# A change to a kernel

A Trainium2 kernel in Tile for eight cores. Each change is traced through the code before it is run; then its result is given, and at the end why.

## The inputs

From the reference program:

~~~python
kernel_name = 'mk_xattn_ffn_d1_seqx_r2_6088c4'
~~~

The reference program's inputs, by name, type and shape, before any split over the cores:

~~~text
x: bfloat16 [2, 2048, 512]
ctx_1024: bfloat16 [2, 128, 512]
mask_Bx1xSxS2_fk0: bfloat16 [2, 1, 2048, 128]
L0_xattn_wq_w: bfloat16 [512, 512]
L0_xattn_wq_b: bfloat16 [512]
L0_xattn_wk_w: bfloat16 [512, 512]
L0_xattn_wk_b: bfloat16 [512]
L0_xattn_wv_w: bfloat16 [512, 512]
L0_xattn_wv_b: bfloat16 [512]
L0_xattn_wo_w: bfloat16 [512, 512]
L0_xattn_wo_b: bfloat16 [512]
L0_ffn_w_freq_real: bfloat16 [512, 512]
L0_ffn_w_freq_imag: bfloat16 [512, 512]
L0_ffn_bias: bfloat16 [512]
~~~

## The kernel

This version passes the check below.

~~~python
import numpy as np
import concourse.bass as bass
import concourse.tile as tile
from concourse import mybir
from concourse.kernels.custom_comms.operand import get_peer_info
from concourse.libnrt import PhysicalAddress, logical_to_physical_core_id
from concourse.masks import make_identity
BF = mybir.dt.bfloat16
F32 = mybir.dt.float32
ACT = mybir.ActivationFunctionType
ALU = mybir.AluOpType
ENG = mybir.EngineType
D = 512
H = 16
HD = 32
ROWS = 512
KEYS = 128
N_CORES = 8
TINY = 1e-33
SAFE = 60.0
WARM = 8
LOADS = (
    "x0", "cs", "x1", "x23", "wq", "bqk", "wk", "wr", "ms", "wv", "bo", "wi", "ft", "bf", "wo", "gt",
)
EPS = 1e-5
def input_shard_spec():
    rows = ("core_b", "hbm")
    return {
        "x": ("core_a", rows, None),
        "ctx_1024": ("core_a", None, None),
        "mask_Bx1xSxS2_fk0": ("core_a", None, rows, None),
    }
def _bf16(a):
    import jax.numpy as jnp
    return np.asarray(jnp.asarray(a.astype(np.float32)).astype(jnp.bfloat16))
def _tables():
    k = np.arange(D)
    ang = 2.0 * np.pi * ((k[:, None] * k[None, :]) % D) / D
    C, S = np.cos(ang), np.sin(ang)
    f = np.zeros((4, 128, 2, 2, 192))
    g = np.zeros((2, 128, 4, 512))
    for nb in range(4):
        for par in range(2):
            n = slice(nb * 128 + par, nb * 128 + 128, 2)
            t = np.concatenate([S[:256, n], C[:256, n], -S[:256, n]], axis=1)
            f[nb, :, :, par] = t.reshape(2, 128, 192).transpose(1, 0, 2)
    for jh in range(2):
        j = slice(jh * 256, jh * 256 + 256)
        t = np.concatenate([C[:, j], -S[:, j]], axis=1) / D
        g[jh] = t.reshape(4, 128, 512).transpose(1, 0, 2)
    return _bf16(f), _bf16(g)
ORDER = [
    "st0:DVE", "st1:DVE", "rs0", "xh0:DVE", "xt0", "st2:DVE", "st3:DVE", "pb", "ct", "pbe:DVE",
    "rs1", "xe0:ACT", "q0", "rs2", "xh2:DVE", "q0e:DVE", "xh1:Pool", "xt2", "cte:ACT", "rs3",
    "xe2:DVE", "xh3:Pool", "xt1", "xe1:ACT", "fr0:Pool", "qq0:DVE", "k", "q1", "ke:DVE", "fr1:DVE",
    "s0", "mt", "kq:ACT", "q1e:DVE", "mte:DVE", "kn", "knm", "qq1:Pool", "s1", "e0", "nz0",
    "pa0:Pool", "e1", "xt3", "xe3:ACT", "v", "nz1", "ve:ACT", "pc0:DVE", "s2", "e2", "pb0:DVE",
    "fi1:Pool", "fi0:DVE", "q3", "q3e:ACT", "nz2", "s3", "q2", "e3", "pb1:DVE", "pc1:Pool",
    "pa1:DVE", "nz3", "q2e:ACT", "pc2:Pool", "pc3:Pool", "pv0", "qq3:ACT", "pa2:Pool", "u00", "u01",
    "pb2:DVE", "s4", "rc0", "xb1:Pool", "pv1", "qq2:ACT", "pb3:DVE", "nt0", "s5", "rc1", "pa3:DVE",
    "u10", "u11", "e4", "pv3", "e5", "nt1", "nz4", "ue0:ACT", "xb0:Pool", "pv2", "ue1:ACT", "s6",
    "a0", "nz5", "ae0:ACT", "pc5:Pool", "xb2:Pool", "rc3", "qn", "mb:DVE", "pa4:DVE", "qnm", "e6",
    "m", "rc2", "me:ACT", "ga", "pb4:Pool", "b0", "bd", "nt2", "nt3", "pc4:DVE", "pb5:Pool", "a1",
    "ae1:ACT", "x10", "fl", "s7", "c0", "b1", "ce0:ACT", "fle", "mo0", "e7", "pv4", "nm0", "nz6",
    "ag", "pa5:Pool", "vl", "x11", "xf0:Pool", "rc4", "sq0", "pa6:Pool", "pc6:Pool", "pv5",
    "pb6:Pool", "c1", "nt4", "rc5", "nt5", "nz7", "ce1:ACT", "l20", "if", "a2", "pc7:Pool",
    "pa7:DVE", "d0", "r20", "y00", "pb7:DVE", "ae2:ACT", "b2", "y01", "z01", "mo1", "nm1", "sq1",
    "i01", "x12", "pv6", "rc6", "nt6", "pv7", "c2", "ce2:ACT", "l21", "z00", "rc7", "xf1:Pool",
    "xb3:Pool", "r21", "d1", "nt7", "y10", "a3", "ae3:ACT", "i00", "mo2", "y11", "xf2:DVE", "b3",
    "nm2", "x13", "z10", "d2", "sq2", "o01", "l22", "z11", "r22", "o00", "i10", "i11", "o10", "y20",
    "z20", "o11", "i20", "y21", "c3", "ce3:ACT", "z21", "i21", "mo3", "o20", "o21", "d3",
    "xf3:Pool", "nm3", "sq3", "l23", "r23", "y30", "z30", "i30", "y31", "z31", "i31", "o30", "o31",
]
class Plan:
    def __init__(self):
        self.t = {}
    def add(self, name, eng, dur, deps=(), emit=None, at=None, take=None, give=(), alt=None):
        assert name not in self.t, name
        self.t[name] = dict(
            name=name, eng=eng, dur=dur, deps=list(deps), emit=emit, at=at, take=take,
            give=list(give), alt=alt,
        )
    def order(self):
        assert {e.split(":")[0] for e in ORDER} == set(self.t)
        return ORDER
def kernel(tc, ins, outs):
    nc = tc.nc
    x = ins["x"][:, :, :][0].rearrange("(p t) d -> p t d", t=4)
    ctx = ins["ctx_1024"][:, :, :][0]
    mask = ins["mask_Bx1xSxS2_fk0"][:, :, :, :][0, 0].rearrange("(p t) k -> p t k", t=4)
    out = outs[0][:, :, :].rearrange("b s d -> (b s) d")
    ftab_np, gtab_np = _tables()
    ftab = nc.inline_tensor(ftab_np, name="ftab")
    gtab = nc.inline_tensor(gtab_np, name="gtab")
    def wview(name):
        return ins[name][:, :].rearrange("(kb p) d -> p kb d", p=128)
    with (
        tc.tile_pool(name="const", bufs=1) as cp,
        tc.tile_pool(name="work", bufs=2) as wp,
        tc.tile_pool(name="small", bufs=4) as sp,
        tc.tile_pool(name="redo", bufs=1) as rp,
        tc.tile_pool(name="psc", bufs=2, space=bass.MemoryType.PSUM) as psc,
        tc.tile_pool(name="pctx", bufs=2, space=bass.MemoryType.PSUM) as pctx,
        tc.tile_pool(name="pgen", bufs=2, space=bass.MemoryType.PSUM) as pgen,
        tc.manual_schedule(
            engines={ENG.PE, ENG.Activation, ENG.DVE, ENG.Pool, ENG.SP}
        ),
    ):
        xs = cp.tile([128, 4, D], BF, name="xs")
        cs = cp.tile([128, D], BF, name="cs")
        bqk = cp.tile([8, 128], BF, name="bqk")
        wk = cp.tile([128, 4, D], BF, name="wk")
        wq = cp.tile([128, 4, D], BF, name="wq")
        ms = cp.tile([128, 4, KEYS], BF, name="ms")
        wv = cp.tile([128, 4, D], BF, name="wv")
        bv = cp.tile([1, D], BF, name="bv")
        wr = cp.tile([128, 4, D], BF, name="wr")
        wi = cp.tile([128, 4, D], BF, name="wi")
        bo = cp.tile([128, D], BF, name="bo")
        bf = cp.tile([128, D], BF, name="bf")
        ft = cp.tile([128, 2, 2, 192], BF, name="ft")
        gt = cp.tile([128, 4, 512], BF, name="gt")
        wo = cp.tile([128, 4, D], BF, name="wo")
        nc.scalar.preload_act_table_set("natural_log_exp_and_others")
        def load_freq(t, name):
            w = wview(name)
            nc.gpsimd.memset(t[0:1, 0], 0.0)
            nc.sync.dma_start(t[1:128, 0], w[1:128, 0])
            nc.sync.dma_start(t[:, 1:4], w[:, 1:4])
        pid = []
        def load(name):
            if name in ("x0", "x1"):
                t = int(name[1])
                nc.sync.dma_start(xs[:, t], x[:, t])
            elif name == "wq":
                nc.sync.dma_start(wq[:], wview("L0_xattn_wq_w"))
            elif name == "cs":
                nc.sync.dma_start(cs[:], ctx[:, :])
            elif name == "x23":
                nc.sync.dma_start(xs[:, 2:4], x[:, 2:4])
            elif name == "bqk":
                nc.sync.dma_start(bqk[0:4, :], ins["L0_xattn_wq_b"][:].rearrange("(a b) -> a b", b=128))
                nc.sync.dma_start(bqk[4:8, :], ins["L0_xattn_wk_b"][:].rearrange("(a b) -> a b", b=128))
            elif name == "wk":
                nc.sync.dma_start(wk[:], wview("L0_xattn_wk_w"))
            elif name == "ms":
                nc.sync.dma_start(ms[:], mask)
            elif name == "wv":
                nc.sync.dma_start(bv[:], ins["L0_xattn_wv_b"][:].rearrange("(a b) -> a b", a=1))
                nc.sync.dma_start(wv[:], wview("L0_xattn_wv_w"))
            elif name == "wr":
                load_freq(wr, "L0_ffn_w_freq_real")
            elif name == "wi":
                load_freq(wi, "L0_ffn_w_freq_imag")
            elif name == "ft":
                pid.append(nc.sync.partition_id())
                tab = ftab[:, :, :, :, :][bass.ds(pid[0] // 2, 1)]
                nc.sync.dma_start(ft[:], tab.rearrange("a p k r n -> (a p) k r n"))
            elif name == "gt":
                tab = gtab[:, :, :, :][bass.ds(pid[0] % 2, 1)]
                nc.sync.dma_start(gt[:], tab.rearrange("a p k n -> (a p) k n"))
            elif name == "bo":
                nc.sync.dma_start(bo[:], ins["L0_xattn_wo_b"][:].partition_broadcast(128))
            elif name == "bf":
                nc.sync.dma_start(bf[:], ins["L0_ffn_bias"][:].partition_broadcast(128))
            elif name == "wo":
                nc.sync.dma_start(wo[:], wview("L0_xattn_wo_w"))
        for name in LOADS:
            load(name)
        tiny = cp.tile([128, 128], BF, name="tiny")
        nc.vector.memset(tiny[:], TINY)
        epst = cp.tile([128, 1], F32, name="epst")
        nc.vector.memset(epst[:], EPS)
        mean_w = cp.tile([128, 1], BF, name="mean_w")
        nc.vector.memset(mean_w[:], -1.0 / D)
        one = cp.tile([1, 128], BF, name="one")
        nc.vector.memset(one[:], 1.0)
        va = cp.tile([128, H, HD + 1], BF, name="va")
        nc.vector.memset(va[:], 1.0)
        heads = cp.tile([128, 4, 128], BF, name="heads")
        nc.gpsimd.memset(heads[:], 0.0)
        for blk in range(4):
            for g in range(4):
                nc.gpsimd.memset(heads[g * 32 : g * 32 + 32, blk, blk * 4 + g : 128 : 16], 1.0)
        ones = cp.tile([128, 128], BF, name="ones")
        nc.vector.memset(ones[:], 1.0)
        ident = cp.tile([128, 128], BF, name="ident")
        make_identity(nc, ident[:])
        def keep_warm(n):
            w = psc.tile([128, 512], F32, name="warm", tag="sps")
            for _ in range(n):
                nc.tensor.matmul(
                    w[:], tiny[:], va[:].rearrange("p h d -> p (h d)")[:, 0:512],
                    start=True, stop=True,
                )
        def transposes(src, pool=pgen, tag="gen"):
            pt = pool.tile([128, len(src), 128], BF, name="pt", tag=tag)
            for i, s in enumerate(src):
                nc.tensor.transpose(pt[:, i], s, ident[:])
            return pt
        def blocks(ap):
            return [ap[:, i * 128 : (i + 1) * 128] for i in range(4)]
        def phys(logical):
            return PhysicalAddress.from_phys(logical_to_physical_core_id(logical))
        def engines(src, dst):
            return bin(get_peer_info(src, dst).peer_dma_mask).count("1")
        def sb(name, shape, dtype=BF):
            return cp.tile(shape, dtype, name=name)
        bT = sb("bT", [128, 8], F32)
        cT = sb("cT", [128, 4, KEYS])
        xh = sb("xh", [128, 4, D])
        xT = sb("xT", [128, 4, ROWS])
        qT = sb("qT", [128, 4, ROWS])
        kT = sb("kT", [128, 4, KEYS])
        mT = sb("mT", [128, 4, 128])
        xb = sb("xb", [128, 4, D], F32)
        ctl = sb("ctl", [128, 4, D])
        x1 = sb("x1", [128, 4, D])
        x1b = sb("x1b", [128, 4, D], F32)
        ys = {(t, h): sb(f"ys{t}{h}", [128, 2, D // 2]) for t in range(4) for h in range(2)}
        sdr = sb("sdr", [128, 2, 2, D])
        sdi = sb("sdi", [128, 2, 2, D])
        uT = sb("uT", [128, 4, 256])
        msl = sb("msl", [128, 256])
        qq = sb("qq", [128, 4, ROWS])
        kk = sb("kk", [128, 4, KEYS])
        mb = sb("mb", [128, 4, KEYS])
        peak = sb("peak", [128, 4], F32)
        unsafe = sb("unsafe", [128, 128])
        flag = sb("flag", [1, 2], F32)
        flag_i = sb("flag_i", [1, 1], mybir.dt.int32)
        mall = sb("mall", [128, N_CORES, 256])
        rx = sb("rx", [128, 4, 2, N_CORES - 1, D // 2])
        P = Plan()
        ps, tl = {}, {}
        def small(name):
            tl[name] = sp.tile([128, 1], F32, name=name, tag=name.rstrip("0123456789"))
            return tl[name]
        def copy_out(dst, src):
            def emit(eng):
                if eng == "ACT":
                    nc.scalar.copy(dst(), src())
                else:
                    nc.vector.tensor_copy(dst(), src())
            return emit
        def evac(name, src, dst, dep=None, act=478, dve=331, view=lambda ap: ap, first="ACT"):
            d = {"ACT": act, "DVE": dve}
            P.add(
                name, first, d[first], [dep or src],
                copy_out(dst, lambda: view(ps[src][:])), give=[src], alt=d,
            )
        def transpose_piece(name, src, pool=pgen, tag="gen"):
            def emit():
                ps[name] = transposes(src(), pool, tag)
            return emit
        P.add("ct", "PE", 430, emit=transpose_piece("ct", lambda: blocks(cs)), at="cs", take="gen")
        evac("cte", "ct", lambda: cT[:])
        def emit():
            ps["pb"] = pctx.tile([128, 8], BF, name="pb", tag="cps")
            nc.tensor.transpose(ps["pb"][:], bqk[:], ident[0:8, 0:8])
        P.add("pb", "PE", 60, emit=emit, at="bqk", take="cps")
        evac("pbe", "pb", lambda: bT[:], act=58, dve=70)
        def emit():
            ps["k"] = pgen.tile([128, 4, KEYS], F32, name="kps", tag="gen")
            for d in range(4):
                for k in range(4):
                    nc.tensor.matmul(
                        ps["k"][:, d], wk[:, k, d * 128 : (d + 1) * 128], cT[:, k],
                        start=(k == 0), stop=(k == 3),
                    )
        P.add("k", "PE", 986, ["cte"], emit, at="wk", take="gen")
        def add_bias(dst, src, b0, n, width):
            nc.vector.tensor_tensor(
                dst, src, bT[:, b0 : b0 + n].unsqueeze(2).broadcast_to([128, n, width]), ALU.add
            )
        def bias_evac(name, src, dst, b0, n, width, first):
            def emit(eng):
                if eng == "DVE":
                    add_bias(dst, ps[src][:], b0, n, width)
                else:
                    for i in range(n):
                        nc.scalar.activation(
                            dst[:, i], ps[src][:, i], ACT.Identity, bias=bT[:, b0 + i : b0 + i + 1]
                        )
            d = {"DVE": 602, "ACT": n * (144 + int(width * 0.833))}
            P.add(name, first, d[first], [src, "pbe"], emit, give=[src], alt=d)
        bias_evac("ke", "k", kT[:], 4, 4, KEYS, "DVE")
        def emit():
            ps["v"] = pgen.tile([128, D], F32, name="vps", tag="gen")
            for k in range(4):
                nc.tensor.matmul(ps["v"][:], cT[:, k], wv[:, k], start=(k == 0), stop=False)
            nc.tensor.matmul(ps["v"][:], one[:], bv[:], start=False, stop=True)
        P.add("v", "PE", 1310, ["cte"], emit, at="wv", take="gen")
        evac(
            "ve", "v", lambda: va[:, :, 0:HD], dve=602,
            view=lambda ap: ap.rearrange("p (h d) -> p h d", h=H),
        )
        P.add(
            "mt", "PE", 264, emit=transpose_piece("mt", lambda: [ms[:, t] for t in range(4)], pctx, "cps"),
            at="ms", take="cps",
        )
        evac("mte", "mt", lambda: mT[:])
        for t in range(4):
            def emit(eng, t=t):
                mv = tl["mv", t] = sp.tile([128, 2], F32, name="mv", tag="mv")
                if eng == "DVE":
                    st = sp.tile([128, 6], F32, name="st", tag="st")
                    nc.vector.bn_stats(st[:], xs[:, t])
                    nc.vector.bn_aggr(mv[:], st[:])
                else:
                    junk = wp.tile([128, D], BF, name="junk")
                    nc.scalar.activation(
                        junk[:], xs[:, t], ACT.Identity, scale=1.0 / D, accum_out=mv[:, 0:1]
                    )
                    shift = sp.tile([128, 1], F32, name="shift", tag="shift")
                    nc.scalar.mul(shift[:], mv[:, 0:1], -(D**-0.5))
                    nc.scalar.activation(
                        junk[:], xs[:, t], ACT.Square, scale=D**-0.5, bias=shift[:],
                        accum_out=mv[:, 1:2],
                    )
            P.add(
                f"st{t}", "DVE", 810, emit=emit, at=("x0", "x1", "x23", "x23")[t],
                alt={"DVE": 810, "ACT": 1750},
            )
            def emit(t=t):
                nc.scalar.activation(small(f"lnx{t}")[:], tl["mv", t][:, 1:2], ACT.Ln, bias=epst[:])
                nc.scalar.activation(small(f"rsx{t}")[:], tl[f"lnx{t}"][:], ACT.Exp, scale=-0.5)
            P.add(f"rs{t}", "ACT", 430, [f"st{t}"], emit)
            def emit(eng, t=t):
                (nc.vector if eng == "DVE" else nc.gpsimd).tensor_scalar(
                    xh[:, t], xs[:, t], tl["mv", t][:, 0:1], tl[f"rsx{t}"][:], ALU.subtract, ALU.mult
                )
            P.add(f"xh{t}", "DVE", 323, [f"rs{t}"], emit, alt={"DVE": 323, "Pool": 2043})
            P.add(
                f"xt{t}", "PE", 264, [f"xh{t}"],
                transpose_piece(f"xt{t}", lambda t=t: blocks(xh[:, t]), pctx, "cps"), take="cps",
            )
            evac(f"xe{t}", f"xt{t}", lambda t=t: xT[:, :, t * 128 : (t + 1) * 128])
        def q_piece(name, r0, n, blks):
            def emit():
                ps[name] = pgen.tile([128, len(blks), n], F32, name="qps", tag="gen")
                for i, db in enumerate(blks):
                    for k in range(4):
                        nc.tensor.matmul(
                            ps[name][:, i], wq[:, k, db * 128 : (db + 1) * 128], xT[:, k, r0 : r0 + n],
                            start=(k == 0), stop=(k == 3),
                        )
            P.add(
                name, "PE", 1050, [f"xe{t}" for t in range(r0 // 128, (r0 + n) // 128)], emit,
                at="wq", take="gen",
            )
        q_piece("q0", 0, 128, range(4))
        bias_evac("q0e", "q0", qT[:, :, 0:128], 0, 4, 128, "DVE")
        q_piece("q1", 128, 128, range(4))
        bias_evac("q1e", "q1", qT[:, :, 128:256], 0, 4, 128, "DVE")
        q_piece("q2", 256, 256, range(0, 2))
        bias_evac("q2e", "q2", qT[:, 0:2, 256:512], 0, 2, 256, "ACT")
        q_piece("q3", 256, 256, range(2, 4))
        bias_evac("q3e", "q3", qT[:, 2:4, 256:512], 2, 2, 256, "ACT")
        for t in range(4):
            P.add(
                f"xb{t}", "Pool", 1105, [], at="bo",
                emit=lambda eng, t=t: (nc.vector if eng == "DVE" else nc.gpsimd).tensor_tensor(
                    xb[:, t], xs[:, t], bo[:], ALU.add
                ),
                alt={"Pool": 1105, "DVE": 602},
            )
        for nm, w, sd in (("r", wr, sdr), ("i", wi, sdi)):
            for par, op in enumerate((ALU.add, ALU.subtract)):
                P.add(
                    f"f{nm}{par}", "DVE", 602, [], at="w" + nm,
                    emit=lambda eng, w=w, sd=sd, par=par, op=op: (
                        nc.vector if eng == "DVE" else nc.gpsimd
                    ).tensor_tensor(sd[:, par], w[:, 0:2], w[:, 2:4], op),
                    alt={"DVE": 602, "Pool": 2170},
                )
        for op in range(2):
            for o in range(2):
                def emit(op=op, o=o):
                    if o == 0:
                        ps[f"u{op}0"] = pgen.tile([128, 2, 2, 64, 2], F32, name="ups", tag="gen")
                    c = op * 2 + o
                    ob = slice(c * 128, (c + 1) * 128)
                    for par in range(2):
                        dst = ps[f"u{op}0"][:, o, :, :, par]
                        for k in range(2):
                            nc.tensor.matmul(
                                dst, sdr[:, par, k, ob], ft[:, k, par, 64:192],
                                start=(k == 0), stop=False,
                            )
                        for k in range(2):
                            nc.tensor.matmul(
                                dst, sdi[:, par, k, ob], ft[:, k, par, 0:128],
                                start=False, stop=(k == 1),
                            )
                deps = ["fr0", "fr1", "fi0", "fi1"] if o == 0 else [f"u{op}0"]
                P.add(
                    f"u{op}{o}", "PE", 470, deps, emit, at="ft", take="gen" if o == 0 else None
                )
            evac(
                f"ue{op}", f"u{op}0", lambda op=op: uT[:, op * 2 : op * 2 + 2], dep=f"u{op}1", dve=602,
                view=lambda ap: ap.rearrange("p o c n r -> p o (c n r)"),
            )
        def emit():
            ps["m"] = pgen.tile([128, 256], F32, name="mps", tag="gen")
            for o in range(4):
                nc.tensor.matmul(ps["m"][:], uT[:, o, 0:128], gt[:, o, 0:256], start=(o == 0), stop=False)
                nc.tensor.matmul(ps["m"][:], uT[:, o, 128:256], gt[:, o, 256:512], start=False, stop=(o == 3))
        P.add("m", "PE", 1048, ["ue0", "ue1"], emit, at="gt", take="gen")
        evac("me", "m", lambda: msl[:], act=264, dve=335)
        cc_of = []
        def emit():
            cc = cc_of[0]
            for arm in tc.SwitchCoreId([ENG.Pool], n=128):
                rank = arm.logical % N_CORES
                base = arm.logical - rank
                nrecv = 0
                for off in range(1, N_CORES):
                    to = phys(base + (rank + off) % N_CORES)
                    peer = get_peer_info(arm.pa, to)
                    cc.remote_dma(
                        mall[:, rank], msl[:], remote_sem=cc.sems[0],
                        pid=peer.peer_pid, routing_id=peer.peer_routing_id,
                        dma_engine_mask=peer.peer_dma_mask, local_sem=cc.sems[1],
                    )
                    nrecv += engines(to, arm.pa)
                nc.gpsimd.tensor_copy(mall[:, rank], msl[:])
                cc.wait_inc(cc.sems[0], nrecv, acquire=[mall[:]])
        P.add("ga", "Pool", 1000, ["me"], emit)
        P.add("ag", "AG", 3500, ["ga"])
        def square(name, src, dst, dep, n):
            def emit(eng):
                if eng == "ACT":
                    nc.scalar.activation(dst(), src(), ACT.Square)
                else:
                    e = nc.vector if eng == "DVE" else nc.gpsimd
                    e.tensor_tensor(dst(), src(), src(), ALU.mult)
            P.add(name, "Pool", 1105, [dep], emit, alt={"Pool": 1105, "ACT": 569, "DVE": 335})
        square("kq", lambda: kT[:], lambda: kk[:], "ke", 512)
        square("qq0", lambda: qT[:, :, 0:128], lambda: qq[:, :, 0:128], "q0e", 512)
        square("qq1", lambda: qT[:, :, 128:256], lambda: qq[:, :, 128:256], "q1e", 512)
        square("qq2", lambda: qT[:, 0:2, 256:512], lambda: qq[:, 0:2, 256:512], "q2e", 512)
        square("qq3", lambda: qT[:, 2:4, 256:512], lambda: qq[:, 2:4, 256:512], "q3e", 512)
        def norms(name, src, n, deps, dur, col):
            def emit():
                ps[name] = pgen.tile([128, n], F32, name="nps", tag="gen")
                for k in range(4):
                    nc.tensor.matmul(
                        ps[name][:], heads[:, k], src[:, k],
                        start=(k == 0), stop=(k == 3),
                    )
            P.add(name, "PE", dur, deps, emit, take="gen")
            def emit():
                nc.vector.tensor_reduce(
                    peak[:, col : col + 1], ps[name][:], mybir.AxisListType.X, ALU.max
                )
            P.add(name + "m", "DVE", 70 + int(n * 1.04), [name], emit, give=[name])
        norms("kn", kk, KEYS, ["kq"], 230, 0)
        norms("qn", qq, ROWS, [f"qq{i}" for i in range(4)], 870, 1)
        def emit(eng):
            if eng == "DVE":
                nc.vector.scalar_tensor_tensor(
                    mb[:], ms[:], 0.0, ms[:], ALU.not_equal, ALU.not_equal
                )
            else:
                nc.gpsimd.tensor_scalar(mb[:], ms[:], 0.0, 1.0, ALU.is_equal, ALU.subtract)
                nc.gpsimd.tensor_tensor(mb[:], mb[:], ms[:], ALU.add)
                nc.gpsimd.tensor_tensor(mb[:], mb[:], mb[:], ALU.mult)
        P.add("mb", "DVE", 602, [], emit, at="ms", alt={"DVE": 602, "Pool": 3315})
        def emit():
            nc.vector.tensor_tensor(peak[:, 2:3], peak[:, 0:1], peak[:, 1:2], ALU.mult)
            nc.vector.tensor_scalar(
                unsafe[:], peak[:, 2:3].broadcast_to([128, 128]), float(SAFE * SAFE * HD), 0.0,
                ALU.is_le, ALU.is_equal,
            )
        P.add("bd", "DVE", 340, ["knm", "qnm"], emit)
        def emit():
            ps["fl"] = pctx.tile([128, 128], F32, name="fps", tag="cps")
            for t in range(4):
                nc.tensor.matmul(ps["fl"][:], ones[:], mb[:, t], start=(t == 0), stop=False)
            nc.tensor.matmul(ps["fl"][:], ones[:], unsafe[:], start=False, stop=True)
        P.add("fl", "PE", 300, ["bd", "mb"], emit, take="cps")
        def emit():
            nc.vector.tensor_reduce(flag[:, 0:1], ps["fl"][0:1], mybir.AxisListType.X, ALU.max)
            nc.vector.tensor_scalar(flag_i[:], flag[:, 0:1], 0.0, None, ALU.is_gt)
        P.add("fle", "DVE", 330, ["fl"], emit, give=["fl"])
        bad = []
        def redo():
            kd = rp.tile([128, 4, 4, KEYS], BF, name="kd")
            nc.vector.memset(kd[:], 0.0)
            for g in range(4):
                pr = slice(g * 32, g * 32 + 32)
                nc.vector.tensor_copy(kd[pr, :, g], kT[pr])
            vv = rp.tile([128, H, HD], BF, name="vv")
            nc.vector.tensor_copy(vv[:], va[:, :, 0:HD])
            identf = rp.tile([128, 128], F32, name="identf")
            nc.vector.tensor_copy(identf[:], ident[:])
            redo_ps = psc.tile([128, 8, 128], F32, name="redo_ps", tag="sps")
            s_ps = p_ps = redo_ps
            c_ps = redo_ps[:].rearrange("p (b g) r -> p b g r", b=2)
            for i in range(8):
                t, half = divmod(i, 2)
                for b in range(2):
                    blk = half * 2 + b
                    nc.tensor.matmul(
                        s_ps[:, b * 4 : b * 4 + 4], qT[:, blk, t * 128 : (t + 1) * 128], kd[:, blk],
                        start=True, stop=True,
                    )
                sm = rp.tile([128, 8, KEYS], F32, name="sm")
                nc.vector.scalar_tensor_tensor(
                    sm[:], s_ps[:], float(HD) ** -0.5,
                    ms[:, t].unsqueeze(1).broadcast_to([128, 8, KEYS]), ALU.mult, ALU.mult,
                )
                zs = rp.tile([128, 8, KEYS], F32, name="zs")
                nc.vector.tensor_scalar(zs[:], sm[:], 0.0, -1e9, ALU.is_equal, ALU.mult)
                nc.vector.tensor_tensor(sm[:], sm[:], zs[:], ALU.add)
                r = rp.tile([128, 3, 8], F32, name="r")
                nc.vector.tensor_reduce(r[:, 0], sm[:], mybir.AxisListType.X, ALU.max)
                nc.vector.tensor_tensor(
                    sm[:], sm[:], r[:, 0].unsqueeze(2).broadcast_to([128, 8, KEYS]), ALU.subtract
                )
                nc.scalar.activation(sm[:], sm[:], ACT.Exp)
                nc.vector.tensor_reduce(r[:, 1], sm[:], mybir.AxisListType.X, ALU.add)
                nc.vector.reciprocal(r[:, 2], r[:, 1])
                nc.vector.tensor_tensor(
                    sm[:], sm[:], r[:, 2].unsqueeze(2).broadcast_to([128, 8, KEYS]), ALU.mult
                )
                for j in range(8):
                    nc.tensor.transpose(p_ps[:, j], sm[:, j], identf[:])
                pt = rp.tile([128, 8, 128], BF, name="pt")
                nc.scalar.copy(pt[:], p_ps[:])
                for b in range(2):
                    h = (half * 2 + b) * 4
                    nc.tensor.matmul(
                        c_ps[:, b], vv[:, h : h + 4].rearrange("p h d -> p (h d)"),
                        pt[:, b * 4 : b * 4 + 4], start=True, stop=True,
                    )
                if half == 0:
                    ct = rp.tile([128, 4, 128], BF, name="ct")
                for g in range(4):
                    pr = slice(g * 32, g * 32 + 32)
                    nc.scalar.copy(ct[pr, half * 2 : half * 2 + 2], c_ps[pr, :, g])
                if half == 0:
                    continue
                bank = [redo_ps[:, a : a + 4].rearrange("p a b -> p (a b)") for a in (0, 4)]
                for k in range(4):
                    nc.tensor.matmul(bank[0], ct[:, k], wo[:, k], start=(k == 0), stop=(k == 3))
                z = sm[:, 0:4].rearrange("p a b -> p (a b)")
                zb = sm[:, 4:8].rearrange("p a b -> p (a b)")
                nc.vector.tensor_tensor(z, bank[0], xs[:, t], ALU.add)
                nc.vector.tensor_tensor(z, z, bo[:], ALU.add)
                nc.vector.tensor_tensor(zb, z, bf[:], ALU.add)
                st = rp.tile([128, 8], F32, name="st")
                nc.vector.bn_stats(st[:, 0:6], z)
                nc.vector.bn_aggr(st[:, 6:8], st[:, 0:6])
                nc.scalar.activation(st[:, 0:1], st[:, 7:8], ACT.Ln, bias=epst[:])
                nc.scalar.activation(st[:, 1:2], st[:, 0:1], ACT.Exp, scale=-0.5)
                for k in range(4):
                    nc.tensor.transpose(redo_ps[:, 4 + k], sm[:, k], identf[:])
                zt = rp.tile([128, 4, 128], BF, name="zt")
                nc.scalar.copy(zt[:], redo_ps[:, 4:8])
                for k in range(4):
                    nc.tensor.matmul(
                        bank[0], zt[:, k], mall[:, 2 * k : 2 * k + 2].rearrange("p a f -> p (a f)"),
                        start=(k == 0), stop=(k == 3),
                    )
                for h in range(2):
                    hc = slice(h * 256, h * 256 + 256)
                    nc.vector.scalar_tensor_tensor(
                        ys[t, h][:, 0], bank[0][:, hc], st[:, 1:2], zb[:, hc], ALU.mult, ALU.add
                    )
        def emit():
            bad.append(
                nc.values_load(
                    flag_i[0:1, 0:1], engines=[ENG.PE, ENG.Activation, ENG.DVE], min_val=0, max_val=1,
                    skip_runtime_bounds_check_because="the flag is the result of a comparison",
                )
            )
        P.add("vl", "IF", 150, ["fle"], emit)
        def emit():
            with tc.If(bad[0] != 0):
                redo()
        P.add(
            "if", "IF", 450, ["vl", "q0e", "q1e", "q2e", "q3e", "ke", "ve"], emit,
            take="sps", give=["if"],
        )
        for i in range(8):
            t, gp = divmod(i, 2)
            def emit(i=i, t=t, gp=gp):
                ps[f"s{i}"] = psc.tile([128, 2, 4, 128], F32, name="sps", tag="sps")
                for blk in range(4):
                    for g in range(2):
                        pr = slice((gp * 2 + g) * 32, (gp * 2 + g) * 32 + 32)
                        nc.tensor.matmul(
                            ps[f"s{i}"][:, g, blk], kT[pr, blk], qT[pr, blk, t * 128 : (t + 1) * 128],
                            start=True, stop=True,
                        )
            q = {0: ["q0e"], 1: ["q1e"], 2: ["q2e", "q3e"], 3: ["q2e", "q3e"]}[t]
            P.add(f"s{i}", "PE", 373, ["ke"] + q, emit, take="sps")
            def emit(i=i):
                tl[f"e{i}"] = wp.tile([128, 8, 128], BF, name="e", tag="e", bufs=8)
                nc.scalar.activation(
                    tl[f"e{i}"][:], ps[f"s{i}"][:].rearrange("p g b r -> p (g b) r"),
                    ACT.Exp, scale=float(HD) ** -0.5,
                )
            P.add(f"e{i}", "ACT", 904, [f"s{i}"], emit)
            def emit(i=i, t=t):
                tl[f"nz{i}"] = wp.tile([128, 8, 128], BF, name="nz", tag="nz", bufs=8)
                nc.vector.scalar_tensor_tensor(
                    tl[f"nz{i}"][:], ps[f"s{i}"][:].rearrange("p g b r -> p (g b) r"), 0.0,
                    mT[:, t].unsqueeze(1).broadcast_to([128, 8, 128]),
                    ALU.not_equal, ALU.mult,
                )
                tl[f"p{i}"] = tl[f"nz{i}"]
            P.add(f"nz{i}", "DVE", 1135, [f"e{i}", "mte"], emit, give=[f"s{i}"])
            for nm, a, b, first in (("pa", 0, 2, "DVE"), ("pb", 2, 4, "Pool"), ("pc", 4, 8, "Pool")):
                def emit(eng, i=i, a=a, b=b):
                    e = nc.vector if eng == "DVE" else nc.gpsimd
                    e.tensor_tensor(
                        tl[f"p{i}"][:, a:b], tl[f"e{i}"][:, a:b], tl[f"nz{i}"][:, a:b], ALU.mult
                    )
                d = {"DVE": 67 + (b - a) * 67, "Pool": 60 + (b - a) * 262}
                P.add(f"{nm}{i}", first, d[first], [f"nz{i}"], emit, alt=d)
            def emit(i=i, gp=gp):
                cps = ps[f"pv{i}"] = pctx.tile([128, 4, 2, HD + 1], F32, name="cps", tag="cps")
                vg = va[:].rearrange("p (b r) d -> p b r d", r=4)[:, :, gp * 2 : gp * 2 + 2]
                nc.tensor.matmul(cps[:], tiny[:], vg, start=True, stop=False, skip_group_check=True)
                for g in range(2):
                    for blk in range(4):
                        nc.tensor.matmul(
                            cps[:, blk, g], tl[f"p{i}"][:, g * 4 + blk], vg[:, blk, g],
                            start=False, stop=(g == 1 and blk == 3), skip_group_check=True,
                        )
            P.add(f"pv{i}", "PE", 436, [f"pa{i}", f"pb{i}", f"pc{i}", "ve"], emit, take="cps")
            def emit(i=i):
                tl[f"rc{i}"] = sp.tile([128, 4, 2], F32, name="rc", tag="rc")
                nc.vector.reciprocal(tl[f"rc{i}"][:], ps[f"pv{i}"][:, :, :, HD])
            P.add(f"rc{i}", "DVE", 115, [f"pv{i}"], emit)
            def emit(i=i, t=t, gp=gp):
                nc.vector.tensor_tensor(
                    ctl[:, t].rearrange("p (b r d) -> p b r d", b=4, r=4)[:, :, gp * 2 : gp * 2 + 2],
                    ps[f"pv{i}"][:, :, :, 0:HD],
                    tl[f"rc{i}"][:].unsqueeze(3).broadcast_to([128, 4, 2, HD]),
                    ALU.mult,
                )
            P.add(f"nt{i}", "DVE", 335, [f"rc{i}"], emit, give=[f"pv{i}"])
        order = []
        def send(t, h):
            cc = cc_of[0]
            order.append((t, h))
            got = cc.sems[2 + 2 * t + h]
            hc = slice(h * 256, h * 256 + 256)
            for arm in tc.SwitchCoreId([ENG.Pool, ENG.SP], n=128):
                rank = arm.logical % N_CORES
                base = arm.logical - rank
                root = phys(base)
                if rank:
                    peer = get_peer_info(arm.pa, root)
                    cc.remote_dma(
                        rx[:, t, h, rank - 1], ys[t, h][:, 0], remote_sem=got,
                        pid=peer.peer_pid, routing_id=peer.peer_routing_id,
                        dma_engine_mask=peer.peer_dma_mask, local_sem=cc.sems[1],
                    )
                else:
                    total = sum(engines(phys(base + r_), root) for r_ in range(1, N_CORES))
                    cc.wait_inc(got, total, acquire=[rx[:, t, h]])
                    ov = out.rearrange("(c p t) d -> t p c d", t=4, p=128)
                    nc.sync.dma_start(ov[t][:, 0, hc], ys[t, h][:, 0])
                    nc.sync.dma_start(ov[t][:, 1:8, hc], rx[:, t, h])
                if len(order) == 8:
                    n = sum(
                        engines(arm.pa, phys(base + (rank + off) % N_CORES)) for off in range(1, N_CORES)
                    )
                    if rank:
                        n += 8 * engines(arm.pa, root)
                    cc.wait_inc(
                        cc.sems[1], n, acquire_for_writing=[msl[:], *(ys[k][:] for k in order)],
                        block_collective=True,
                    )
        for t in range(4):
            P.add(
                f"a{t}", "PE", 264, [f"nt{2 * t}", f"nt{2 * t + 1}"],
                transpose_piece(f"a{t}", lambda t=t: blocks(ctl[:, t])), take="gen",
            )
            tl[f"ae{t}"] = cp.tile([128, 4, 128], BF, name=f"cTt{t}")
            evac(f"ae{t}", f"a{t}", lambda t=t: tl[f"ae{t}"][:])
            def emit(t=t):
                ps[f"b{t}"] = pgen.tile([128, D], F32, name="ops", tag="gen")
                for k in range(4):
                    nc.tensor.matmul(
                        ps[f"b{t}"][:], tl[f"ae{t}"][:, k], wo[:, k], start=(k == 0), stop=(k == 3)
                    )
            P.add(f"b{t}", "PE", 1052, [f"ae{t}"], emit, at="wo", take="gen")
            P.add(
                f"x1{t}", "DVE", 602, [f"b{t}", f"xb{t}"],
                lambda t=t: nc.vector.tensor_tensor(x1[:, t], ps[f"b{t}"][:], xb[:, t], ALU.add),
                give=[f"b{t}"],
            )
            P.add(
                f"xf{t}", "Pool", 1105, [f"x1{t}"],
                lambda eng, t=t: (nc.vector if eng == "DVE" else nc.gpsimd).tensor_tensor(
                    x1b[:, t], x1[:, t], bf[:], ALU.add
                ),
                at="bf", alt={"Pool": 1105, "DVE": 602},
            )
            P.add(
                f"c{t}", "PE", 264, [f"x1{t}"],
                transpose_piece(f"c{t}", lambda t=t: blocks(x1[:, t])), take="gen",
            )
            tl[f"ce{t}"] = cp.tile([128, 4, 128], BF, name=f"x1T{t}")
            evac(f"ce{t}", f"c{t}", lambda t=t: tl[f"ce{t}"][:])
            def emit(t=t):
                ps[f"mo{t}"] = pctx.tile([128, 1], F32, name="nmean_ps", tag="cps")
                for k in range(4):
                    nc.tensor.matmul(
                        ps[f"mo{t}"][:], tl[f"ce{t}"][:, k], mean_w[:], start=(k == 0), stop=(k == 3)
                    )
            P.add(f"mo{t}", "PE", 76, [f"ce{t}"], emit, take="cps")
            P.add(
                f"nm{t}", "ACT", 52, [f"mo{t}"],
                lambda t=t: nc.scalar.copy(small(f"nmean{t}")[:], ps[f"mo{t}"][:]), give=[f"mo{t}"],
            )
            def emit(t=t):
                junk = wp.tile([128, D], BF, name="junk")
                nc.scalar.activation(
                    junk[:], x1[:, t], ACT.Square, bias=tl[f"nmean{t}"][:],
                    accum_out=small(f"ssd{t}")[:],
                )
            P.add(f"sq{t}", "ACT", 740, [f"nm{t}"], emit)
            P.add(
                f"l2{t}", "ACT", 188, [f"sq{t}"],
                lambda t=t: nc.scalar.activation(
                    small(f"lny{t}")[:], tl[f"ssd{t}"][:], ACT.Ln, bias=epst[:], scale=1.0 / D
                ),
            )
            P.add(
                f"r2{t}", "ACT", 95, [f"l2{t}"],
                lambda t=t: nc.scalar.activation(
                    small(f"rsy{t}")[:], tl[f"lny{t}"][:], ACT.Exp, scale=-0.5
                ),
            )
            def emit(t=t):
                ps[f"d{t}"] = pgen.tile([128, D], F32, name="yps", tag="gen")
                for k in range(4):
                    nc.tensor.matmul(
                        ps[f"d{t}"][:], tl[f"ce{t}"][:, k],
                        mall[:, 2 * k : 2 * k + 2].rearrange("p a f -> p (a f)"),
                        start=(k == 0), stop=(k == 3),
                    )
            P.add(f"d{t}", "PE", 1052, [f"ce{t}", "ag"], emit, take="gen")
            for h in range(2):
                hc = slice(h * 256, h * 256 + 256)
                P.add(
                    f"y{t}{h}", "DVE", 397, [f"d{t}", f"r2{t}", f"xf{t}", "if"] + [f"y{t}0"] * h,
                    lambda t=t, h=h, hc=hc: nc.vector.scalar_tensor_tensor(
                        ys[t, h][:, bass.ds(bad[0], 1)].rearrange("p a f -> p (a f)"), ps[f"d{t}"][:, hc], tl[f"rsy{t}"][:], x1b[:, t, hc],
                        ALU.mult, ALU.add,
                    ),
                    give=[f"d{t}"] * h,
                )
                P.add(f"z{t}{h}", "Pool", 250, [f"y{t}{h}"], lambda t=t, h=h: send(t, h))
                P.add(f"i{t}{h}", "IN", 1210, [f"z{t}{h}"])
                P.add(f"o{t}{h}", "OUT", 1480, [f"i{t}{h}"])
        keep_warm(WARM)
        with tc.collective(
            replica_groups=[list(range(N_CORES))], shared_outs=[mall[:], rx[:]], sems=10
        ) as cc:
            cc_of.append(cc)
            for entry in P.order():
                name, _, eng = entry.partition(":")
                piece = P.t[name]
                if piece["alt"]:
                    piece["emit"](eng or piece["eng"])
                elif piece["emit"]:
                    piece["emit"]()
~~~

## The check

Each version is built for the chip and then run in the instruction-level simulator with its race detector on. The run must end, and the outputs must be finite and agree with the reference within bounds. A version can fail by a data race, a semaphore race, a deadlock, NaN or inf, wrong values, a read of memory that it has not written, or a refusal by the build. The simulator fills memory that was never written with NaN and refuses most reads of bytes that still belong to an earlier tile. Tile gives a tile its slot at its first write; tiles of one tag take their slots in the order in which the code first writes them, while other ready work may be reordered; a deadlock over slots is found when the kernel is built.

## Change 1, to the kernel above

~~~diff
--- before.py
+++ after.py
@@ -19,8 +19,9 @@
 TINY = 1e-33
 SAFE = 60.0
 WARM = 8
+NEAR_FAR = (1, 2, 8)
 LOADS = (
-    "x0", "cs", "x1", "x23", "wq", "bqk", "wk", "wr", "ms", "wv", "bo", "wi", "ft", "bf", "wo", "gt",
+    "x0", "x23", "x1", "cs", "wq", "bqk", "wk", "ms", "wr", "ft", "wv", "wi", "gt", "bo", "bf", "wo",
 )
 EPS = 1e-5
 def input_shard_spec():
@@ -50,26 +51,27 @@
         g[jh] = t.reshape(4, 128, 512).transpose(1, 0, 2)
     return _bf16(f), _bf16(g)
 ORDER = [
-    "st0:DVE", "st1:DVE", "rs0", "xh0:DVE", "xt0", "st2:DVE", "st3:DVE", "pb", "ct", "pbe:DVE",
-    "rs1", "xe0:ACT", "q0", "rs2", "xh2:DVE", "q0e:DVE", "xh1:Pool", "xt2", "cte:ACT", "rs3",
-    "xe2:DVE", "xh3:Pool", "xt1", "xe1:ACT", "fr0:Pool", "qq0:DVE", "k", "q1", "ke:DVE", "fr1:DVE",
-    "s0", "mt", "kq:ACT", "q1e:DVE", "mte:DVE", "kn", "knm", "qq1:Pool", "s1", "e0", "nz0",
-    "pa0:Pool", "e1", "xt3", "xe3:ACT", "v", "nz1", "ve:ACT", "pc0:DVE", "s2", "e2", "pb0:DVE",
-    "fi1:Pool", "fi0:DVE", "q3", "q3e:ACT", "nz2", "s3", "q2", "e3", "pb1:DVE", "pc1:Pool",
-    "pa1:DVE", "nz3", "q2e:ACT", "pc2:Pool", "pc3:Pool", "pv0", "qq3:ACT", "pa2:Pool", "u00", "u01",
-    "pb2:DVE", "s4", "rc0", "xb1:Pool", "pv1", "qq2:ACT", "pb3:DVE", "nt0", "s5", "rc1", "pa3:DVE",
-    "u10", "u11", "e4", "pv3", "e5", "nt1", "nz4", "ue0:ACT", "xb0:Pool", "pv2", "ue1:ACT", "s6",
-    "a0", "nz5", "ae0:ACT", "pc5:Pool", "xb2:Pool", "rc3", "qn", "mb:DVE", "pa4:DVE", "qnm", "e6",
-    "m", "rc2", "me:ACT", "ga", "pb4:Pool", "b0", "bd", "nt2", "nt3", "pc4:DVE", "pb5:Pool", "a1",
-    "ae1:ACT", "x10", "fl", "s7", "c0", "b1", "ce0:ACT", "fle", "mo0", "e7", "pv4", "nm0", "nz6",
-    "ag", "pa5:Pool", "vl", "x11", "xf0:Pool", "rc4", "sq0", "pa6:Pool", "pc6:Pool", "pv5",
-    "pb6:Pool", "c1", "nt4", "rc5", "nt5", "nz7", "ce1:ACT", "l20", "if", "a2", "pc7:Pool",
-    "pa7:DVE", "d0", "r20", "y00", "pb7:DVE", "ae2:ACT", "b2", "y01", "z01", "mo1", "nm1", "sq1",
-    "i01", "x12", "pv6", "rc6", "nt6", "pv7", "c2", "ce2:ACT", "l21", "z00", "rc7", "xf1:Pool",
-    "xb3:Pool", "r21", "d1", "nt7", "y10", "a3", "ae3:ACT", "i00", "mo2", "y11", "xf2:DVE", "b3",
-    "nm2", "x13", "z10", "d2", "sq2", "o01", "l22", "z11", "r22", "o00", "i10", "i11", "o10", "y20",
-    "z20", "o11", "i20", "y21", "c3", "ce3:ACT", "z21", "i21", "mo3", "o20", "o21", "d3",
-    "xf3:Pool", "nm3", "sq3", "l23", "r23", "y30", "z30", "i30", "y31", "z31", "i31", "o30", "o31",
+    "st0:DVE", "st3:DVE", "rs0", "xh0:DVE", "rs3", "xt0", "ct", "xh3:Pool", "xe0:ACT", "st1:DVE",
+    "rs1", "pb", "st2:DVE", "pbe:ACT", "rs2", "fr0:Pool", "q0", "xh1:DVE", "xt1", "fr1:Pool", "xt3",
+    "cte:DVE", "q0e:DVE", "k", "xe1:ACT", "qq0:ACT", "mb:DVE", "xe3:ACT", "ke:DVE", "kq:ACT", "q1",
+    "xh2:DVE", "s0", "e0", "q1e:DVE", "xt2", "mt", "kn", "xe2:DVE", "mte:DVE", "s1", "e1", "knm",
+    "nz0", "qq1:ACT", "q3", "v", "pb0:Pool", "q3e:ACT", "s3", "q2", "nz1", "s2", "pa0:Pool",
+    "ve:ACT", "fi0:DVE", "e3", "q2e:ACT", "fi1:DVE", "pb1:Pool", "u00", "pc0:DVE", "xb1:Pool",
+    "pv0", "e2", "pa1:DVE", "nz3", "pb3:Pool", "u01", "pc1:DVE", "rc0", "u10", "xb2:Pool", "pv1",
+    "nz2", "rc1", "s4", "u11", "s5", "nt0", "qq3:ACT", "ue0:ACT", "qq2:ACT", "e4", "nt1", "qn",
+    "pc2:DVE", "ue1:ACT", "pb2:Pool", "pa3:Pool", "pa2:DVE", "e5", "nz4", "pv2", "pc3:Pool", "qnm",
+    "a0", "ae0:ACT", "s6", "pv3", "m", "nz5", "me:ACT", "pc4:Pool", "rc3", "pa5:DVE", "b0", "e6",
+    "rc2", "nt3", "nt2", "xb0:Pool", "bd", "pb4:Pool", "a1", "ga", "pa4:DVE", "ag", "fl", "s7",
+    "ae1:ACT", "x10", "pb5:Pool", "c0", "ce0:ACT", "b1", "fle", "nz6", "mo0", "pv4", "e7", "nm0",
+    "pc5:Pool", "xf0:Pool", "vl", "x11", "pv5", "rc4", "nt4", "pc6:Pool", "sq0", "c1", "rc5", "nt5",
+    "nz7", "ce1:ACT", "if", "a2", "pa6:Pool", "pb7:DVE", "pb6:Pool", "l20", "d0", "ae2:ACT", "b2",
+    "r20", "pc7:Pool", "mo1", "y00", "nm1", "z00", "n00", "pa7:DVE", "sq1", "pv6", "y01", "x12",
+    "pv7", "l21", "o00n", "z01", "rc7", "c2", "n01", "o01n", "rc6", "r21", "nt7", "i01", "i00",
+    "ce2:ACT", "o01f", "o00f", "d1", "xf1:Pool", "nt6", "a3", "ae3:ACT", "xf2:Pool", "y10", "mo2",
+    "y11", "nm2", "z10", "b3", "xb3:Pool", "sq2", "l22", "d2", "r22", "x13", "i10", "c3", "z11",
+    "i11", "ce3:ACT", "mo3", "y20", "o10", "o11", "y21", "z20", "z21", "i20", "i21", "o20",
+    "xf3:Pool", "o21", "nm3", "d3", "sq3", "l23", "r23", "y30", "z30", "y31", "z31", "n31", "i30",
+    "o30", "o31n", "i31", "o31f",
 ]
 class Plan:
     def __init__(self):
@@ -644,11 +646,13 @@
                     ALU.mult,
                 )
             P.add(f"nt{i}", "DVE", 335, [f"rc{i}"], emit, give=[f"pv{i}"])
-        order = []
+        order, later = [], []
         def send(t, h):
             cc = cc_of[0]
             order.append((t, h))
-            got = cc.sems[2 + 2 * t + h]
+            sent = len(order)
+            got = cc.sems[1 + sent]
+            far_got = cc.sems[10 + NEAR_FAR.index(sent)] if sent in NEAR_FAR else got
             hc = slice(h * 256, h * 256 + 256)
             for arm in tc.SwitchCoreId([ENG.Pool, ENG.SP], n=128):
                 rank = arm.logical % N_CORES
@@ -657,16 +661,28 @@
                 if rank:
                     peer = get_peer_info(arm.pa, root)
                     cc.remote_dma(
-                        rx[:, t, h, rank - 1], ys[t, h][:, 0], remote_sem=got,
+                        rx[:, t, h, rank - 1], ys[t, h][:, 0],
+                        remote_sem=got if rank < 4 else far_got,
                         pid=peer.peer_pid, routing_id=peer.peer_routing_id,
                         dma_engine_mask=peer.peer_dma_mask, local_sem=cc.sems[1],
                     )
                 else:
-                    total = sum(engines(phys(base + r_), root) for r_ in range(1, N_CORES))
-                    cc.wait_inc(got, total, acquire=[rx[:, t, h]])
                     ov = out.rearrange("(c p t) d -> t p c d", t=4, p=128)
+                    def store(a, b, sem=got, t=t, h=h, hc=hc):
+                        cc.wait_inc(
+                            sem, sum(engines(phys(base + r_), root) for r_ in range(a, b)),
+                            acquire=[rx[:, t, h, a - 1 : b - 1]],
+                        )
+                        nc.sync.dma_start(ov[t][:, a:b, hc], rx[:, t, h, a - 1 : b - 1])
                     nc.sync.dma_start(ov[t][:, 0, hc], ys[t, h][:, 0])
-                    nc.sync.dma_start(ov[t][:, 1:8, hc], rx[:, t, h])
+                    if sent in NEAR_FAR:
+                        store(1, 4)
+                        later.append(lambda f=store, sem=far_got: f(4, 8, sem))
+                        if sent != 1:
+                            while later:
+                                later.pop(0)()
+                    else:
+                        store(1, 8)
                 if len(order) == 8:
                     n = sum(
                         engines(arm.pa, phys(base + (rank + off) % N_CORES)) for off in range(1, N_CORES)
@@ -760,10 +776,18 @@
                 )
                 P.add(f"z{t}{h}", "Pool", 250, [f"y{t}{h}"], lambda t=t, h=h: send(t, h))
                 P.add(f"i{t}{h}", "IN", 1210, [f"z{t}{h}"])
-                P.add(f"o{t}{h}", "OUT", 1480, [f"i{t}{h}"])
+                if (t, h) in ((0, 0), (0, 1), (3, 1)):
+                    P.add(f"n{t}{h}", "NIN", 290, [f"z{t}{h}"])
+                    P.add(f"o{t}{h}n", "OUT", 740, [f"n{t}{h}"])
+                    P.add(
+                        f"o{t}{h}f", "OUT", 740,
+                        [f"i{t}{h}"] + ([f"o{t}{h}n"] if t else ["o01n"] * h + ["o00n"]),
+                    )
+                else:
+                    P.add(f"o{t}{h}", "OUT", 1480, [f"i{t}{h}"])
         keep_warm(WARM)
         with tc.collective(
-            replica_groups=[list(range(N_CORES))], shared_outs=[mall[:], rx[:]], sems=10
+            replica_groups=[list(range(N_CORES))], shared_outs=[mall[:], rx[:]], sems=13
         ) as cc:
             cc_of.append(cc)
             for entry in P.order():
~~~

### Trace

1. The hunks in order.
- Constants: `NEAR_FAR = (1, 2, 8)` is new and `LOADS` is permuted.
- `ORDER` is replaced. It sets the issue order on each engine and the first-write order in tags `sps`, `cps` and `gen` (two slots each) and in the small SBUF tags.
- `send`: a list `later` now stands beside `order`. Semaphores become `cc.sems[1 + sent]` and `cc.sems[10..12]`. The root's single wait and store are split into rows 1:4 and 4:8 for sends 1, 2 and 8.
- Plan entries `n..`, `o..n` and `o..f` are added for (0,0), (0,1) and (3,1).
- `sems=10` becomes `sems=13`.

2. `LOADS`. Could `gt` use `pid[0]` before `ft` appends it? The new list has `"wr", "ft", "wv", "wi", "gt"`, so `ft` still precedes `gt`. All sixteen names remain. Closed.

3. Names in `ORDER`. `assert {e.split(":")[0] for e in ORDER} == set(self.t)` needs `n00, n01, n31, o00n, o00f, o01n, o01f, o31n, o31f` present and `o00, o01, o31` absent. All nine are listed, and the three old ones are gone. The groups `pa`, `pb`, `pc`, `nt`, `rc`, `xb` and `xf` are complete. The new entries carry no `emit`, so they issue nothing.

4. `gen` slots. First writes run ct, q0, k, q1, kn, q3, v, q2, u00, u10, qn, a0, m, b0, a1, c0, b1, c1, a2, d0, b2, c2, d1, a3, b3, d2, c3, d3. Each needs a free slot, freed by the last reader of a tile before it:
- k needs `cte`, q1 needs `q0e`, kn needs `ke`, q3 needs `q1e`, v needs `knm`;
- q2 needs `q3e`, u00 needs `ve`, u10 needs `q2e`, qn needs `ue0`, a0 needs `ue1`;
- c2 needs `y01`, d1 needs `x12`, b3 needs `ae3`, d3 needs `ce3`.
Each of these stands earlier in the list. Closed.

5. `cps` slots. The order is xt0, pb, xt1, xt3, xt2, mt, pv0, pv1, pv2, pv3, fl, mo0, pv4, pv5, mo1, pv6, pv7, mo2, mo3. xt3 needs `pbe:ACT`, pv4 needs `fle`, pv5 needs `nm0`, pv6 needs `nt5`, pv7 needs `nm1`, mo2 needs `nt7`. All precede their takers.

6. `sps` slots. The order is warm, s0, s1, s3, s2, s4, s5, s6, s7, then the redo tile. Does s3 before s2 close a cycle? s3 takes s0's slot, freed by `nz0`; `nz0` needs `e0` and `mte`, both issued earlier. s2 takes s1's, freed by `nz1`; s4 takes s3's after `nz3`; s5 takes s2's after `nz2`. The redo tile takes s6's after `nz6`. No cycle.

7. Producers before consumers. `pv1` needs pa1, pb1, pc1, all listed. `pv3` follows pa3, pb3, pc3; `pv7` follows pa7, pb7, pc7. `qn` follows qq0, qq1, qq3, qq2. `y10` follows `d1`, `r21` and `xf1`; `x10` follows `xb0`; `x13` follows `xb3`. `pbe:ACT` copies PSUM to fp32 SBUF, a legal ScalarE read. Closed.

8. Semaphore indices. `z00, z01, z10, z11, z20, z21, z30, z31` give `sent` 1..8, so `got` is `sems[2]..sems[9]`. The far ones are `sems[10]`, `sems[11]` and `sems[12]`. With 13 semaphores, 12 is the last legal index. Senders choose `got if rank < 4 else far_got`; the root's ranges `range(1, 4)` and `range(4, 8)` cover the same ranks. Rows `a - 1 : b - 1` are 0:3 and 3:7 of seven. The counts match for one wait each.

9. How often is each deferred far wait emitted? The body lies in `for arm in tc.SwitchCoreId([ENG.Pool, ENG.SP], n=128)`, which uses `arm.logical` as a Python integer. `base = arm.logical - rank` allows bases beyond 0. Taking n=128 as 128 arms, the root branch is traced for logical 0, 8, ..., 120: sixteen times.

10. Send 1, first trip: arm 0 emits `store(1, 4)` and appends a lambda. `if sent != 1` is false, so nothing is popped. Arm 8 appends a second, and so on to arm 120. `later` was created once, outside `send`, so it leaves send 1 with sixteen lambdas.

11. Send 2, arm 0: it emits `store(1, 4)` for (0,1) and appends a seventeenth. Then `while later: later.pop(0)()` drains all seventeen inside arm 0. Sixteen call the (0,0) `store(4, 8)` on `sems[10]`. Their `base`, `root` and `ov` are read from the finished first frame, where base is 120 after the last trip. The peer counts are thus taken for cores 120..127; the code does not show whether these differ from cores 0..7.

12. Middle trip, arm 8 of send 2: `later` holds only its own lambda, so that arm never waits on `sems[10]` or stores (0,0) rows 4:8. The last arm, 120, is the same. At send 8 each arm appends and drains its own, which is correct. The misplacement is confined to send 1's far half.

13. What do sixteen waits on arm 0 meet? The increments on `sems[10]` come once, from ranks 4..7, at send 1: one set of `engines` counts. The body of `wait_inc` is not printed. Its name and its use with `nrecv` say that it waits for that many increments. Each semaphore elsewhere is waited on once per core, so repetition was never exercised. If each wait consumes or advances by its count, the second asks for a second set that no core sends, and core 0 stops. If it only compares with a level, all sixteen pass and rewrite identical rows. The Trainium skill's hang page lists an unsatisfiable set of semaphore waits as a usual cause of a hang.

14. Remaining places. Splitting the store leaves disjoint output ranges 0, 1:4 and 4:8, and `acquire` names just the rows read. The final local count on `sems[1]` still includes `8 * engines(arm.pa, root)` on every rank but the root, because each of these ranks still sends the root eight DMAs. `ga` on Pool follows `me`, and no peer's gather depends on root's later work. These close.

15. Weighing: slots, names, indices and counts all close. The open fault is the shared `later` list, which gathers sixteen deferred waits and emits them all in arm 0, against one set of increments. On the reading of `wait_inc` as fresh increments, core 0 waits for ever at its second wait on `sems[10]`. A level-style wait, or a switch yielding just one root arm, would let the version through. The forecast is a hang.

Verdict before the run: it deadlocks (chance of passing: 36 in 100).

### Result

The version deadlocked.

~~~text
concourse.bass_interp.DeadlockException: Deadlock detected!
 Core 0 deadlocked waiting for Sem96 (barrier_Pool_Activation_PE_DVE_SP_gather), sem=3 is_ge 4 in instruction I-10863
 Core 0 deadlocked waiting for Sem97 (barrier_Pool_Activation_PE_DVE_SP_release), sem=0 is_ge 1 in instruction I-10857
~~~

## Trying a fix

Steps 9 to 13 find it. Core 0's gather stands at 3 of 4, so one engine never arrived, likely SP behind `sems[10]`; release stays 0. Sixteen announcements sum there. A repair needs one deferred queue per root arm and that arm's `base` and `root` bound into `store`.

~~~diff
--- before.py
+++ after.py
@@ -647,5 +647,5 @@
                 )
             P.add(f"nt{i}", "DVE", 335, [f"rc{i}"], emit, give=[f"pv{i}"])
-        order, later = [], []
+        order, later = [], {}
         def send(t, h):
             cc = cc_of[0]
@@ -669,5 +669,5 @@
                 else:
                     ov = out.rearrange("(c p t) d -> t p c d", t=4, p=128)
-                    def store(a, b, sem=got, t=t, h=h, hc=hc):
+                    def store(a, b, sem=got, t=t, h=h, hc=hc, base=base, root=root, ov=ov):
                         cc.wait_inc(
                             sem, sum(engines(phys(base + r_), root) for r_ in range(a, b)),
@@ -678,8 +678,9 @@
                     if sent in NEAR_FAR:
                         store(1, 4)
-                        later.append(lambda f=store, sem=far_got: f(4, 8, sem))
+                        queue = later.setdefault(base, [])
+                        queue.append(lambda f=store, sem=far_got: f(4, 8, sem))
                         if sent != 1:
-                            while later:
-                                later.pop(0)()
+                            while queue:
+                                queue.pop(0)()
                     else:
                         store(1, 8)
~~~

Each root arm now announces `sems[10]` once in send 2, with the count of its own four far ranks, and stores its own rows 4:8. Send 8 keeps its immediate drain. Semaphore indices and slots are unchanged. The remaining risk is a second fault behind the deadlock, such as a race on a far semaphore announced one switch later than its increments. Chance of passing: 87 in 100.

The patched version passed the check.

The run confirms that one queue per root arm ends the deadlock; the patched version was not run on a chip. It cures the fault and gives up nothing of the change: the near and far halves, the deferral and the new orders stay. That `base`, `root` and `ov` had to be bound was not tested alone. "Sixteen announcements" rests on left-out lines, namely that `n=128` yields 128 arms, and the message does not name the engine: SP follows from the code, where `nc.sync.dma_start` reads the acquired rows. The code shows no other place to mend.

## Why change 1 failed

The deciding rule is a settled fact on `cc.wait_inc`: by default it executes nothing but declares a further count, and later accesses to the acquired buffer wait for it. Declared counts on one semaphore add up, and the end of the kernel waits for them too. Before the change, each root arm declared its count and stored within one trip, and no declaration or store was deferred from one arm or send to another. A chip would hang likewise, since the increments do not exist (not run).

The trace in hindsight. The cause is reached. Steps 10 to 12 decided it, with step 13's count of one set of increments against sixteen.

Step 13, "it waits for that many increments", is false: `wait_inc` by default only declares a count. Step 15, "core 0 waits for ever at its second wait on `sems[10]`", is false too: that call holds no engine, and a later SP store reading the acquired rows is what waits.

The result settles step 13's doubt, consuming counts against a plain level: declared counts add up. It also excludes a switch with a single root arm, for which the shared list would have done no harm. Steps 9 and 13 rested on left-out lines; that `n=128` yields 128 arms remains unprinted. Whether counts for cores 120 to 127 differ stays open, since the patched version binds each arm's own `base`. Recounted, the slot orders in steps 4 to 6 hold.

To carry over. When work is deferred through a Python list or closure across a per-core switch, trace which arm appends and which arm drains it, and count the declared increments per semaphore in each arm against those actually sent.
